# A change to a kernel

A Trainium2 kernel in raw Bass. Each change is traced through the code before it is run; then its result is given, and at the end why.

## The kernel

This version passes the check below. Parts that the changes do not touch are left out, as marked.

~~~python
from contextlib import ExitStack
import numpy as np
import concourse.bass as bass
from concourse import mybir
ALU = mybir.AluOpType
ACT = mybir.ActivationFunctionType
AX = mybir.AxisListType
F32 = mybir.dt.float32
F16 = mybir.dt.float16
BF16 = mybir.dt.bfloat16
# ... lines 11 to 16 stand in the diff
W_EPS = 1e-6
ROUTED_SCALE = 1.8
BUFS = 4
# ... lines 20 to 30 stand in the diff
    C = H // P
    n_tok = NT * P
    NB = ctx.shape[0]
# ... lines 34 to 41 stand in the diff
        def sb(name, shape, dt=F32):
            return es.enter_context(nc.sbuf_tensor(name, shape, dt))
        def sem(name):
            return es.enter_context(nc.semaphore(name))
        bank = [es.enter_context(nc.psum_tensor(f"bank{i}", [P, 512], F32)) for i in range(8)]
        W_COLS = (L0.S + L0.E) * L0.stride
        arena = sb("arena", [P, W_COLS])
        x_sb = sb("x_sb", [P, NT, H])
        xn = sb("xn", [P, NT, H])
        ident = sb("ident", [P, P])
        ident16 = sb("ident16", [P, P], BF16)
        tri16 = sb("tri16", [P, P], BF16)
        tri_in16 = sb("tri_in16", [P, P], BF16)
        ones16 = sb("ones16", [P, P], BF16)
# ... lines 56 to 62 stand in the diff
        rb0 = sb("rb0", [P, L0.E])
        rw1 = sb("rw1", [P, C, L1.E])
        xg = sb("xg", [P, BUFS, H])
        xT = sb("xT", [P, 2, C, P])
        sg = sb("sg", [P, 2, 2 * L0.J])
        up = sb("up", [P, 2, 2 * L0.J])
# ... lines 69 to 75 stand in the diff
        nt = sb("nt", [P, NT])
        rstd = sb("rstd", [P, NT])
        amc = sb("amc", [P, 16])
        amx = sb("amx", [P, 16])
# ... lines 80 to 84 left out
        dq = sb("dq", [P, NT, C, C])
        small = {L0.name: {}, L1.name: {}}
        def routed(name, shape_of, dt=F32, rows=P):
            flat = sb(name, [rows, max(int(np.prod(shape_of(L))) for L in (L0, L1))], dt)
            for L in (L0, L1):
                shape = shape_of(L)
                v = flat[:, 0:int(np.prod(shape))]
                small[L.name][name] = v.rearrange("p (t k) -> p t k", t=shape[0]) if len(shape) == 2 else v
        routed("lg", lambda L: (NT, L.E))
        routed("m16", lambda L: (NT, L.E), BF16)
        for n in ("top", "idxf"):
            routed(n, lambda L: (NT, 8))
        routed("idx", lambda L: (NT, 8), U32)
# ... lines 98 to 113 stand in the diff
        LATE = 4
        late0 = (W_COLS // L0.stride - LATE) * L0.stride
        at = late0
        v_c, at = part(at, NB * C * H)
        c_c, at = part(at, NB * C * H)
        wq, at = part(at, NB * C * H // 2)
# ... lines 120 to 125 stand in the diff
        RS = {}
        for L, at in ((L0, late0), (L1, L1_SCRATCH_AT)):
            d = {}
            n = NT * L.K * L.E
            d["oh"], at0 = part(at, n)
            d["pr"], at0 = part(at0, n)
            d["base"], at0 = part(at0, NT * L.E)
            d["pos1"], at = part(at, NT * L.K * P // 2)
            d["til1"], at = part(at, NT * L.K * L.tiles // 2)
            at = max(at, at0)
            last = -(-(W_COLS - at) // L0.stride)
            d["xT"], at = part(at, NT * H)
            d["last"] = last
            d["xT"] = d["xT"].rearrange("p (t c m) -> p t c m", t=NT, c=C)
            d["oh"] = d["oh"].rearrange("p (t k e) -> p t k e", t=NT, k=L.K)
            d["pr"] = d["pr"].rearrange("p (t k e) -> p t k e", t=NT, k=L.K)
            d["base"] = d["base"].rearrange("p (t e) -> p t e", t=NT)
# ... lines 143 to 163 left out
        for L in (L0, L1):
# ... lines 165 to 167 left out
        xn_d = {L.name: nc.dram_tensor(L.name + "_xn", (n_tok, H), F32, kind="Internal").ap() for L in (L0, L1)}
        ys_d = {L.name: nc.dram_tensor(L.name + "_ys", (L.tiles * P, H), F32, kind="Internal").ap() for L in (L0, L1)}
# ... lines 170 to 174 left out
        w_shared, w_early, w_late, w1_in = sem("w_shared"), sem("w_early"), sem("w_late"), sem("w1_in")
# ... lines 176 to 180 left out
            sem(n) for n in ("c_mag", "wq_ready", "xq_ready", "xqT_done", "xqT_sb", "xp_done", "x1_ready"))
        rows_back = [sem(f"rows_back{t}") for t in range(NT)]
        rows_in = {L0.name: 16 * L0.K, L1.name: 16 * (L0.K + L1.K)}
        M = {}
# ... lines 185 to 191 stand in the diff
            m["early"] = {n: sem(f"{L.name}_early_{n}") for n in
                          "g_done evacuated h_ready ht_done hT_copied d_done y_copied added".split()}
            m["after"] = {n: sem(f"{L.name}_after_{n}") for n in
                          "g_done evacuated h_ready ht_done hT_copied d_done added".split()}
            M[L.name] = m
        x2_ready, s_done, nm_ready, p_raw, p_ready, tp_done, pT_ready, av_done, x3_ready = (
            sem(n) for n in ("x2_ready", "s_done", "nm_ready", "p_raw", "p_ready", "tp_done", "pT_ready", "av_done", "x3_ready"))
        inv_ready, att_ready = sem("inv_ready"), sem("att_ready")
# ... lines 200 to 211 stand in the diff
        early_work = {n: every[n][:n_early[n]] for n in every}
        after_work = {n: every[n][n_early[n]:] for n in every}
        def inverse_deviation(engine, link, tiles, scale):
            a, b = tiles[0], tiles[-1] + 1
            h, r, w = ve[:, a:b], rstd[:, a:b], nt[:, a:b]
            link(engine.tensor_scalar(h, mv[:, a:b, 1], LN_EPS, -0.5 / scale ** 2, ALU.add, ALU.mult))
            link(engine.tensor_scalar(r.bitcast(I32), h.bitcast(I32), -0.5, float(0x5F3759DF - 2 ** 30 - 2 ** 22),
                                      ALU.mult, ALU.add))
            for _ in range(3):
                link(engine.tensor_tensor(w, h, r, ALU.mult))
                link(engine.tensor_tensor(w, w, r, ALU.mult))
                if engine is nc.vector:
                    link(engine.scalar_tensor_tensor(out=r, in0=w, scalar=1.5, in1=r, op0=ALU.add, op1=ALU.mult))
                else:
                    link(engine.tensor_scalar(w, w, 1.5, None, ALU.add))
                    link(engine.tensor_tensor(r, w, r, ALU.mult))
        by_pool = {5: ((4, 5), SCALE), 12: ((0, 1), 1.0), 14: ((6, 7), SCALE), 20: ((2, 3), 1.0), 28: ((4, 5), 1.0)}
        @block.sync
        def _(sp):
            for t in range(0, NT, 2):
                sp.dma_start(x_sb[:, t:t + 2, :], x[t:t + 2].rearrange("t p h -> p t h")).then_inc(batch_in[t // 2], 16)
            n0 = L0.S + L0.E
            def experts(L, a, b, w_gu, w_dn, done):
                w = arena[:, a * L.stride:b * L.stride].rearrange("p (e c) -> p e c", c=L.stride)
                sp.dma_start(w[:, :, 0:L.gu], w_gu[:, a:b, :]).then_inc(done, 16)
                sp.dma_start(w[0:L.J, :, L.gu:L.stride], w_dn[:, a:b, :]).then_inc(done, 16)
            def store_xn(L):
                m = M[L.name]
                sp.wait_ge(m["xn_ready"], NT)
# ... lines 241 to 252 stand in the diff
            experts(L0, 0, L0.S, w_gu0, w_dn0, w_shared)
            for i, a in enumerate(range(L0.S, n0 - LATE, EARLY)):
                if i == 2:
                    sp.wait_ge(xq_ready, 2)
                experts(L0, a, min(a + EARLY, n0 - LATE), w_gu0, w_dn0, w_early)
            store_xn(L0)
            last = RS["m0"]["last"]
            sp.wait_ge(M["m0"]["table"], 1)
            experts(L0, n0 - LATE, n0 - last, w_gu0, w_dn0, w_late)
            sp.wait_ge(M["m0"]["early"]["g_done"], n_early["m0"])
            sp.wait_ge(M["m0"]["after"]["g_done"], n_mid["m0"])
            experts(L0, n0 - last, n0, w_gu0, w_dn0, w_late)
            store_tiles(L0)
            sp.wait_ge(M["m0"]["d_done"], L0.tiles)
            for b in range(NB):
                sp.dma_start(k_sb[:, 2 * b:2 * b + 2, :], ctx[b].rearrange("(k p) n -> p k n", p=P)).then_inc(kv_in[b], 16)
                sp.dma_start(vT[:, b], ctxT[b].rearrange("(k p) n -> p k n", p=P)).then_inc(kv_in[b], 16)
            for t in range(NT):
                sp.wait_ge(rows_back[t], rows_in["m0"])
# ... lines 272 to 276 left out
            for t in range(NT):
                sp.wait_ge(out_ready, t + 1)
                sp.dma_start(out[t], x_sb[:, t, :]).then_inc(stored, 16)
            sp.wait_ge(stored, 16 * NT)
        @block.gpsimd
        def _(pool):
            step = [0]
            def link(ins):
                step[0] += 1
                ins.then_inc(pool_step, 1)
                pool.wait_ge(pool_step, step[0])
            link(nc.gpsimd.memset(ident[:], 0.0))
            link(nc.gpsimd.memset(ident16[:], 0.0))
            link(nc.gpsimd.memset(ones16[:], 1.0))
            link(nc.gpsimd.memset(ones32[:], 1.0))
            for i in (ident, ident16):
                nc.gpsimd.affine_select(out=i[:], in_=i[:], compare_op=ALU.not_equal, fill=1.0, base=0,
                                        pattern=[[-1, P]], channel_multiplier=1).then_inc(consts, 1)
            nc.gpsimd.affine_select(out=tri16[:], in_=ones16[:], compare_op=ALU.is_gt, fill=0.0, base=0,
# ... lines 296 to 302 stand in the diff
            pool.wait_ge(c_mag, 1)
            link(nc.gpsimd.tensor_tensor(v_c, v_c, c_c, ALU.add))
            nc.gpsimd.tensor_tensor(wq.rearrange("p b k n -> p (b k n)"), v_c, c_c, ALU.subtract).then_inc(wq_ready, 1)
            def early_shared(L):
                q, work = M[L.name]["early"], early_work[L.name]
                for n in range(len(work) + 1):
                    if n < len(work):
                        pool.wait_ge(q["evacuated"], n + 1)
                        if n >= 2:
                            pool.wait_ge(q["ht_done"], n - 1)
                        nc.gpsimd.tensor_tensor(hh[:, n % 2, 0:2 * L.J], sg[:, n % 2, 0:2 * L.J], up[:, n % 2, 0:2 * L.J],
                                                ALU.mult).then_inc(q["h_ready"], 1)
                    if n >= 1:
                        t = work[n - 1][1]
                        pool.wait_ge(q["y_copied"], n)
                        nc.gpsimd.tensor_tensor(x_sb[:, t, :], x_sb[:, t, :], ysb[:, (n - 1) % 2, :],
                                                ALU.add).then_inc(q["added"], 1)
            def gathers(L):
# ... lines 321 to 338 stand in the diff
                    pool.wait_ge(m["y_stored"][b], 16 * (L.tiles // BUFS))
                for t in range(NT):
                    for k in range(L.K):
                        nc.gpsimd.indirect_dma_start(
                            out=back_rows[L.name][:, t, k, :], out_offset=None, in_=ys_d[L.name],
                            in_offset=bass.IndirectOffsetOnAxis(ap=d["back"][:, t, k:k + 1], axis=0)
# ... lines 345 to 348 left out
            for i, g in enumerate(sorted(by_pool)):
                pool.wait_ge(stats_ready, i + 1)
                inverse_deviation(nc.gpsimd, link, *by_pool[g])
                pool.sem_inc(rstd_ready, 1)
            early_shared(L1)
            gathers(L1)
            gather_back(L1)
        @block.scalar
        def _(act):
            act.dma_start(v_c.rearrange("p (b k n) -> p b k n", b=NB, k=C),
                          ctxT.rearrange("b (k p) n -> p b k n", p=P)).then_inc(ctxT_in, 16)
            act.dma_start(rw0[:], router_w0).then_inc(small_in, 16)
            act.dma_start(rb0[:], router_b0.to_broadcast([P, L0.E])).then_inc(small_in, 16)
            act.dma_start(rw1[:], router_w1).then_inc(small_in, 16)
            act.dma_start(gamma_sb[:], gamma.to_broadcast([P, 1])).then_inc(small_in, 16)
            for i in range(2):
                act.wait_ge(xqT_done, i + 1)
                nc.scalar.activation(xqT[:, 4 * i:4 * i + 4].rearrange("p t k m -> p (t k m)"),
                                     bank[i][:].bitcast(BF16), ACT.Copy).then_inc(xqT_sb, 1)
            def router_copies(L, pairs):
                m = M[L.name]
                for i in pairs:
                    act.wait_ge(m["rt_T"], i + 1)
                    nc.scalar.activation(RS[L.name]["xT"][:, 2 * i:2 * i + 2].rearrange("p t c m -> p (t c m)"),
                                         bank[i % 2][:], ACT.Copy).then_inc(m["rt_Tsb"], 1)
            def hT_out(L, q, n):
                act.wait_ge(q["ht_done"], n + 1)
                if n >= 2:
                    act.wait_ge(q["d_done"], n - 1)
                nc.scalar.activation(hT[0:L.J, n % 2].rearrange("p a m -> p (a m)"), bank[6][0:L.J, 0:2 * P],
                                     ACT.Copy).then_inc(q["hT_copied"], 1)
            def early_shared(L):
                q, J2, N = M[L.name]["early"], 2 * L.J, len(early_work[L.name])
                for n in range(N + 1):
                    if n >= 1:
                        hT_out(L, q, n - 1)
                    if n < N:
                        act.wait_ge(q["g_done"], n + 1)
                        if n >= 2:
                            act.wait_ge(q["h_ready"], n - 1)
                        nc.scalar.activation(sg[:, n % 2, 0:J2], bank[4 + n % 2][:, 0:J2], ACT.Silu)
                        nc.scalar.activation(up[:, n % 2, 0:J2], bank[4 + n % 2][:, J2:2 * J2],
                                             ACT.Copy).then_inc(q["evacuated"], 1)
                    if n >= 1:
                        act.wait_ge(q["d_done"], n)
                        if n >= 3:
                            act.wait_ge(q["added"], n - 2)
                        nc.scalar.activation(ysb[:, (n - 1) % 2, :], bank[7][:, 0:H], ACT.Copy).then_inc(q["y_copied"], 1)
            def after_shared(L, a, b):
                q, J2 = M[L.name]["after"], 2 * L.J
                for n in range(a, b + 1):
                    if n > a:
                        hT_out(L, q, n - 1)
                    if n < b:
                        act.wait_ge(q["g_done"], n + 1)
                        if n >= 2:
                            act.wait_ge(q["h_ready"], n - 1)
# ... lines 406 to 434 stand in the diff
            def softmax_exp(g):
                act.wait_ge(nm_ready, g + 1)
                if g >= 4:
# ... lines 438 to 441 left out
            def pT_copy(g):
# ... lines 443 to 445 left out
                nc.scalar.activation(pT_sb[:, g % (2 * HPT)].rearrange("p k q -> p (k q)"), bank[4 + g % 2][:],
                                     ACT.Copy).then_inc(pT_ready, 1)
            for g in range(3):
                softmax_exp(g)
            for g in range(nheads):
                pT_copy(g)
                if g == nheads - 1:
                    router_copies(L1, [0])
                if g + 3 < nheads:
                    softmax_exp(g + 3)
            router_copies(L1, range(1, NT // 2))
            act.wait_ge(M["m1"]["exp_in"], 1)
# ... lines 458 to 463 stand in the diff
        def _(dve):
            step = [0]
            def link(ins):
                step[0] += 1
                ins.then_inc(dve_step, 1)
                dve.wait_ge(dve_step, step[0])
            V = nc.vector
            def statistics(tiles, arrived=None):
                for t in tiles:
                    if arrived is not None and t % 2 == 0:
# ... lines 474 to 501 left out
            V.tensor_scalar(diag[0:16, :], ident[0:16, 0:16], col16[0:16, :], None, ALU.mult).then_inc(diag_ready, 1)
# ... lines 503 to 539 left out
            def routing(L):
                m, d, r = M[L.name], small[L.name], RS[L.name]
                E, K = L.E, L.K
# ... lines 543 to 550 left out
                    link(V.tensor_reduce(d["s1"][:], d["lg"][:], AX.X, ALU.max))
# ... lines 552 to 554 left out
                    link(V.tensor_reduce(d["s2"][:], d["lg"][:], AX.X, ALU.add))
# ... lines 556 to 561 left out
                for t in range(NT):
                    ins = V.max_index(d["idx"][:, t, :], d["top"][:, t, :], d["lg"][:, t, :])
                link(ins)
                link(V.tensor_copy(d["idxf"][:], d["idx"][:]))
                link(V.tensor_tensor(r["oh"], iota_e[:, 0:E].unsqueeze(1).unsqueeze(1).broadcast_to([P, NT, K, E]),
                                     d["idxf"][:, :, 0:K].unsqueeze(3).broadcast_to([P, NT, K, E]), ALU.is_equal))
                with nc.allow_low_precision(reason="sums of at most one 1"):
                    V.tensor_reduce(d["m16"][:], r["oh"].rearrange("p t k e -> p t e k"), AX.X,
                                    ALU.add).then_inc(m["mask"], 1)
                if L is L0:
                    V.tensor_tensor(d["rw"][:], d["top"][:, :, 0:K], d["top"][:, :, 0:1].broadcast_to([P, NT, K]),
                                    ALU.subtract).then_inc(m["exp_in"], 1)
                else:
                    V.tensor_copy(d["rw"][:], d["top"][:, :, 0:K])
                dve.wait_ge(m["counts"], 1)
                link(V.tensor_copy(d["cnt"][0:E, :], bank[3][0:E, 0:1]))
                link(V.tensor_scalar(d["junk"][0:E, :], thr[0:E, :], d["cnt"][0:E, :], None, ALU.is_lt, ALU.add,
                                     accum_out=d["ntc"][0:E, :]))
# ... lines 580 to 588 stand in the diff
                link(V.tensor_reduce(d["slotf"][:], r["pr"], AX.X, ALU.add))
                V.tensor_copy(d["back"][:], d["slotf"][:])
                link(V.tensor_copy(d["sloti"][:], d["slotf"][:]))
# ... lines 592 to 595 left out
                link(V.tensor_tensor(r["til1"], iota16[:, 0:L.tiles].unsqueeze(1).broadcast_to([P, NT * K, L.tiles]),
                                     d["tf"][:].rearrange("p t k -> p (t k)").unsqueeze(2).broadcast_to([P, NT * K, L.tiles]),
                                     ALU.is_equal))
                for t in range(NT):
                    w = r["til1"][:, t * K:(t + 1) * K, :]
                    V.tensor_scalar(w, w, tokid[:, t:t + 1], None, ALU.mult)
                    for k in range(K):
# ... lines 603 to 609 stand in the diff
                V.tensor_copy(d["tab"][:], bank[0][:, 0:L.tiles]).then_inc(m["table"], 1)
            def after_shared(L, a, b, last=False):
                q, J2, work = M[L.name]["after"], 2 * L.J, after_work[L.name]
                for n in range(a, b + 1):
                    if n < b:
                        dve.wait_ge(q["evacuated"], n + 1)
                        if n >= 2:
                            dve.wait_ge(q["ht_done"], n - 1)
                        V.tensor_tensor(hh[:, n % 2, 0:J2], sg[:, n % 2, 0:J2], bank[4 + n % 2][:, J2:2 * J2],
                                        ALU.mult).then_inc(q["h_ready"], 1)
                    if n > a:
                        t = work[n - 1][1]
                        dve.wait_ge(q["d_done"], n)
                        V.tensor_tensor(x_sb[:, t, :], x_sb[:, t, :], bank[7][:, 0:H], ALU.add).then_inc(q["added"], 1)
                        if last and work[n - 1][0] == L.S - 1:
# ... lines 625 to 659 stand in the diff
                for k in range(L.K):
                    ins = V.scalar_tensor_tensor(out=x_sb[:, t, :], in0=rows[:, t, k, :], scalar=d["rw"][:, t, k:k + 1],
                                                 in1=x_sb[:, t, :], op0=ALU.mult, op1=ALU.add)
                    if k < L.K - 1:
                        link(ins)
                ins.then_inc(ready, 1)
# ... lines 666 to 671 stand in the diff
            link(V.tensor_reduce(d["s2"][:], d["rw"][:], AX.X, ALU.add))
            link(V.reciprocal(d["s2"][:], d["s2"][:]))
            link(V.tensor_scalar(d["s2"][:], d["s2"][:], ROUTED_SCALE, None, ALU.mult))
            link(V.tensor_tensor(d["rw"][:], d["rw"][:], d["s2"][:].unsqueeze(2).broadcast_to([P, NT, L0.K]), ALU.mult))
# ... lines 676 to 681 left out
            def tile_out(t):
# ... lines 683 to 685 left out
                V.scalar_tensor_tensor(out=att_sb, in0=bank[6][:, 0:H], scalar=gamma_sb[:], in1=inv_sb,
                                       op0=ALU.mult, op1=ALU.mult).then_inc(att_ready, 1)
# ... lines 688 to 693 left out
            dve.wait_ge(M["m0"]["early"]["added"], n_early["m0"])
            dve.wait_ge(M["m0"]["after"]["added"], n_mid["m0"])
# ... lines 696 to 715 left out
            for g in range(nheads):
# ... lines 717 to 721 left out
                if g - 3 in by_pool:
# ... lines 723 to 726 left out
                    else:
                        normalise(group_tiles, M["m1"]["xn_ready"])
# ... lines 729 to 733 left out
                    dve.wait_ge(x3_ready, t + 1)
            tile_out(NT - 1)
            dve.wait_ge(x3_ready, NT)
# ... lines 737 to 742 stand in the diff
        @block.tensor
        def _(pe):
            T = nc.tensor
            pe.wait_ge(consts, 8)
            pe.wait_ge(amc_ready, 1)
            T.transpose(bank[2][0:16, 0:P], amc[:], ident[:]).then_inc(amcT_done, 1)
            pe.wait_ge(diag_ready, 1)
            T.matmul(bank[3][:, 0:16], ones32[0:16, :], diag[0:16, :], start=True, stop=True).then_inc(amb_done, 1)
            for i in range(2):
                pe.wait_ge(xq_ready, i + 1)
                b16 = bank[i][:].bitcast(BF16)
                for a in range(8):
                    ins = T.transpose(b16[:, a * P:(a + 1) * P], qx[:, (8 * i + a) * P:(8 * i + a + 1) * P], ident16[:])
# ... lines 756 to 765 left out
            def shared_steps(L, part, a, b, start, end):
                q = M[L.name][part]
                work = (early_work if part == "early" else after_work)[L.name]
                J2 = 2 * L.J
                for n in range(start, end):
                    if n > a:
                        pe.wait_ge(q["h_ready"], n)
                        if n >= 2:
                            pe.wait_ge(q["hT_copied"], n - 1)
# ... lines 775 to 777 left out
                        ins.then_inc(q["ht_done"], 1)
                    if n < b:
                        i, t = work[n]
                        if n >= 2:
                            pe.wait_ge(q["evacuated"], n - 1)
                            pe.wait_ge(q["h_ready"], n - 1)
# ... lines 784 to 787 left out
                        ins.then_inc(q["g_done"], 1)
                    if n > a:
                        pe.wait_ge(q["hT_copied"], n)
                        if n >= 2:
                            pe.wait_ge(q["y_copied" if part == "early" else "added"], n - 1)
                        elif part == "after":
                            pe.wait_ge(M[L.name]["early"]["y_copied"], n_early[L.name])
# ... lines 795 to 798 left out
                        ins.then_inc(q["d_done"], 1)
            def turn_rows(L, i):
# ... lines 801 to 808 left out
                ins.then_inc(m["rt_T"], 1)
            def routing(L, rw, w_in, turned=0):
                m, d, r = M[L.name], small[L.name], RS[L.name]
                E, K = L.E, L.K
                for i in range(turned, 2):
                    turn_rows(L, i)
                for i in range(NT // 2):
# ... lines 816 to 818 left out
                    for t in (2 * i, 2 * i + 1):
                        o = bank[2][:, t * E:(t + 1) * E]
                        for c in range(C):
                            ins = T.matmul(o, r["xT"][:, t, c, :], rw[:, c, :], start=(c == 0), stop=(c == C - 1))
                        ins.then_inc(m["logits"], 1)
                N = n_early[L.name]
                pe.wait_ge(*w_in)
                shared_steps(L, "early", 0, N, 0, 1)
                pe.wait_ge(m["mask"], 1)
                for t in range(NT):
                    ins = T.matmul(bank[3][0:E, 0:1], d["m16"][:, t, :], ones16[:, 0:1], start=(t == 0), stop=(t == NT - 1))
                ins.then_inc(m["counts"], 1)
                T.matmul(bank[2][:, 0:NT * E], tri16[:], d["m16"][:].rearrange("p t e -> p (t e)"), start=True, stop=False,
                         skip_group_check=True)
                for t in range(NT - 1):
                    n = NT - 1 - t
                    T.matmul(bank[2][:, (t + 1) * E:NT * E], ones16[:],
                             d["m16"][:, t:t + 1, :].broadcast_to([P, n, E]), start=False, stop=(t == NT - 2),
                             skip_group_check=True)
                pe.wait_ge(m["ntiles"], 1)
# ... lines 839 to 845 stand in the diff
                    pe.wait_ge(m["onehots"], a + 1)
                    ins = T.matmul(bank[0][:, 0:L.tiles], r["pos1"][:, a, :], r["til1"][:, a, :], start=(a == 0),
                                   stop=(a == NT * K - 1))
                ins.then_inc(m["tokens"], 1)
                shared_steps(L, "after", 0, n_mid[L.name], 0, n_mid[L.name] + 1)
            def tiles(L):
# ... lines 852 to 910 stand in the diff
            pe.wait_ge(w_late, 64)
            tiles(L0)
            def scores(p):
# ... lines 914 to 918 left out
                for q in range(2):
                    for g in (2 * p, 2 * p + 1):
                        rows = slice(g % HPT * HEAD, (g % HPT + 1) * HEAD)
                        ins = T.matmul(bank[g % 4][:, q * H:(q + 1) * H], xn[rows, t, q * P:(q + 1) * P], k_sb[rows, t, :],
                                       start=True, stop=True, tile_position=(g % HPT * HEAD, 0))
# ... lines 924 to 934 left out
            def values(t):
# ... lines 936 to 938 left out
                for k in range(2):
                    for h in range(HPT):
                        rows = slice(h * HEAD, (h + 1) * HEAD)
# ... lines 942 to 944 left out
                for k in range(2):
                    for h in range(HPT):
                        rows = slice(h * HEAD, (h + 1) * HEAD)
# ... lines 948 to 965 left out
            shared_steps(L1, "after", n_mid["m1"], len(after_work["m1"]), n_mid["m1"], len(after_work["m1"]) + 1)
def kernel(**inputs):
# ... lines 968 to 974 left out
    def experts(gate, up, down):
        e, i, h = gate.shape
        gu = np.concatenate([gate, up], axis=1).transpose(2, 0, 1).reshape(h // P, P, e, 2 * i).transpose(1, 2, 0, 3)
# ... lines 978 to 988 left out
    H = x.shape[2]
# ... lines 990 to 1002 left out
~~~

## The check

Each version is built for the chip and then run in the instruction-level simulator with its race detector on. The run must end, and the outputs must be finite and agree with the reference within bounds. A version can fail by a data race, a semaphore race, a deadlock, NaN or inf, wrong values, a read of memory that it has not written, or a refusal by the build. The simulator fills memory that was never written with NaN and refuses most reads of bytes that still belong to an earlier tile.

## Change 1, to the kernel above

~~~diff
--- before.py
+++ after.py
@@ -11,6 +11,7 @@
 I32 = mybir.dt.int32
 U32 = mybir.dt.uint32
 P = 128
+BLOCK = 64
 LN_EPS = 1e-5
 FP8_MAX = 448.0
 ACT_EPS = 1e-4
@@ -20,11 +21,11 @@
 EARLY = 9
 HEAD = 32
 class Moe:
-    def __init__(self, name, E, K, half, shared, n_tok, unroll):
+    def __init__(self, name, E, K, half, shared, n_tok):
         self.name, self.E, self.K, self.J, self.S = name, E, K, half, shared
-        most = (n_tok * K + (P - 1) * E) // P
-        self.unroll = unroll
-        self.tiles = -(-most // unroll) * unroll
+        most = (n_tok * K + (BLOCK - 1) * E) // BLOCK
+        self.tiles = -(-most // 2)
+        self.blocks = 2 * self.tiles
         self.gu = 2 * 2 * 2 * half
 def mk_xattn_ffn(nc, x, ctx, ctxT, router_w0, router_b0, w_gu0, w_dn0, gamma, router_w1, w_gu1, w_dn1, out):
     NT, _, H = x.shape
@@ -34,8 +35,8 @@
     HPT = P // HEAD
     nheads = NT * HPT
     SCALE = float(HEAD) ** -0.5
-    L0 = Moe("m0", router_w0.shape[2], 4, w_dn0.shape[0], 1, n_tok, 16)
-    L1 = Moe("m1", router_w1.shape[2], 2, w_dn1.shape[0], 2, n_tok, 8)
+    L0 = Moe("m0", router_w0.shape[2], 4, w_dn0.shape[0], 1, n_tok)
+    L1 = Moe("m1", router_w1.shape[2], 2, w_dn1.shape[0], 2, n_tok)
     for L in (L0, L1):
         L.stride = L.gu + 2 * H
     with ExitStack() as es:
@@ -56,7 +57,7 @@
         ones32 = sb("ones32", [P, P])
         iota16 = sb("iota16", [P, P], F16)
         iota_e = sb("iota_e", [P, L0.E])
-        thr = sb("thr", [P, NT])
+        thr = sb("thr", [P, n_tok // BLOCK])
         tokid = sb("tokid", [P, NT])
         gamma_sb = sb("gamma_sb", [P, 1])
         rw0 = sb("rw0", [P, C, L0.E])
@@ -69,7 +70,6 @@
         hh = sb("hh", [P, 2, 2 * L0.J])
         hT = sb("hT", [P, 2, 2, P])
         ysb = sb("ysb", [P, BUFS, H])
-        gidx = sb("gidx", [P, BUFS], U32)
         st = sb("st", [P, NT, 6])
         mv = sb("mv", [P, NT, 2])
         ve = sb("ve", [P, NT])
@@ -98,16 +98,17 @@
         for n, dt in (("rw", F32), ("slotf", F32), ("tf", F32), ("pf", F32), ("sloti", I32), ("ti", I32), ("pi", I32),
                       ("back", U32)):
             routed(n, lambda L: (NT, L.K), dt)
-        for n in ("s1", "s2", "junk"):
+        for n in ("s1", "s2"):
             routed(n, lambda L: (NT,))
+        routed("junk", lambda L: (n_tok // BLOCK,))
         for n in ("cnt", "ntc", "endc"):
             routed(n, lambda L: (1,))
         routed("ntr", lambda L: (P,), BF16)
-        routed("cmp", lambda L: (L.tiles,), BF16)
+        routed("cmp", lambda L: (L.blocks,), BF16)
         routed("startb", lambda L: (L.E,))
         routed("tab", lambda L: (L.tiles,), U32)
-        routed("te", lambda L: (L.tiles,), rows=1)
-        routed("etab", lambda L: (L.tiles,), I32, rows=1)
+        routed("te", lambda L: (L.blocks,), rows=1)
+        routed("etab", lambda L: (L.blocks,), I32, rows=1)
         nm = sb("att_nm", [P, 4, 2])
         def part(at, cols):
             return arena[:, at:at + cols], at + cols
@@ -120,6 +121,9 @@
         assert at <= W_COLS
         wq = wq.bitcast(BF16).rearrange("p (b k n) -> p b k n", b=NB, k=C)
         v_x = xn[:].rearrange("p t h -> p (t h)")
+        second = {L.name: (v_x[:, 0:2 * L.gu].rearrange("p (b w) -> p b w", b=2), v_x[0:L.J, 2 * L.gu:2 * L.gu + 2 * H])
+                  for L in (L0, L1)}
+        assert all(2 * L.gu + 2 * H <= NT * H for L in (L0, L1))
         qx = ysb[:].rearrange("p s h -> p (s h)").bitcast(BF16)
         xqT = xg[:].rearrange("p s h -> p (s h)").bitcast(BF16).rearrange("p (t k m) -> p t k m", t=NT, k=C)
         L1_SCRATCH_AT, BACK_AT = 24000, 30000
@@ -185,7 +189,7 @@
         for L in (L0, L1):
             m = {n: sem(f"{L.name}_{n}") for n in (
                 "xn_ready xn_stored rt_T rt_Tsb logits exp_in exp_out mask counts ntiles starts "
-                "cmp owner table_e onehots tokens table idx_col idx_seen t_done xT_copied g_done "
+                "cmp owner table_e onehots tokens table t_done xT_copied gu_second dn_second g_done "
                 "sg_ready h_ready ht_done hT_copied d_done y_copied ").split()}
             m["xg_in"] = [sem(f"{L.name}_xg_in{i}") for i in range(BUFS)]
             m["y_stored"] = [sem(f"{L.name}_y_stored{i}") for i in range(BUFS)]
@@ -200,12 +204,6 @@
         stats_ready, rstd_ready = sem("stats_ready"), sem("rstd_ready")
         out_ready, stored = sem("out_ready"), sem("stored")
         block = es.enter_context(nc.Block())
-        def turns(eng, L, turn):
-            n = L.tiles // L.unroll
-            turn(0, 0, True, False)
-            with eng.Fori(1, n - 1) as g:
-                turn(g * L.unroll, g, False, False)
-            turn((n - 1) * L.unroll, n - 1, False, True)
         every = {L.name: [(i, t) for i in range(L.S) for t in range(NT)] for L in (L0, L1)}
         n_early = {"m0": 5, "m1": 2}
         n_mid = {"m0": 3, "m1": 3}
@@ -241,12 +239,9 @@
                 sp.dma_start(xn_d[L.name].rearrange("(t p) h -> p t h", p=P), xn[:]).then_inc(m["xn_stored"], 16)
             def store_tiles(L):
                 m = M[L.name]
-                def turn(base, group, first, last):
-                    for j in range(L.unroll):
-                        sp.wait_ge(m["y_copied"], base + j + 1)
-                        b = j % BUFS
-                        sp.dma_start(ys_d[L.name][bass.ds((base + j) * P, P), :], ysb[:, b, :]).then_inc(m["y_stored"][b], 16)
-                turns(sp, L, turn)
+                for s in range(L.tiles):
+                    sp.wait_ge(m["y_copied"], s + 1)
+                    sp.dma_start(ys_d[L.name][s * P:(s + 1) * P, :], ysb[:, s % BUFS, :]).then_inc(m["y_stored"][s % BUFS], 16)
                 for b in range(BUFS):
                     sp.wait_ge(m["y_stored"][b], 16 * (L.tiles // BUFS))
             sp.wait_ge(ctxT_in, 16)
@@ -296,7 +291,7 @@
                                     pattern=[[1, P]], channel_multiplier=-1).then_inc(consts, 1)
             nc.gpsimd.affine_select(out=tri_in16[:], in_=ones16[:], compare_op=ALU.is_ge, fill=0.0, base=0,
                                     pattern=[[1, P]], channel_multiplier=-1).then_inc(consts, 1)
-            for buf, pattern, rows in ((iota16, [[1, P]], 0), (iota_e, [[1, L0.E]], 0), (thr, [[P, NT]], 0),
+            for buf, pattern, rows in ((iota16, [[1, P]], 0), (iota_e, [[1, L0.E]], 0), (thr, [[BLOCK, n_tok // BLOCK]], 0),
                                        (tokid, [[P, NT]], 1)):
                 nc.gpsimd.iota(buf[:], pattern, base=0, channel_multiplier=rows,
                                allow_small_or_imprecise_dtypes=True).then_inc(consts, 1)
@@ -321,18 +316,13 @@
                 m, d = M[L.name], small[L.name]
                 pool.wait_ge(m["xn_stored"], 16)
                 pool.wait_ge(m["table"], 1)
-                def turn(base, group, first, last):
-                    for j in range(L.unroll):
-                        s, b = base + j, j % BUFS
-                        if not first or j >= BUFS:
-                            pool.wait_ge(m["t_done"], s - BUFS + 1)
-                        nc.gpsimd.tensor_copy(gidx[:, b:b + 1], d["tab"][:, bass.ds(s, 1)]).then_inc(m["idx_col"], 1)
-                        pool.wait_ge(m["idx_col"], s + 1)
-                        pool.sem_inc(m["idx_seen"], 1)
-                        nc.gpsimd.indirect_dma_start(
-                            out=xg[:, b, :], out_offset=None, in_=xn_d[L.name],
-                            in_offset=bass.IndirectOffsetOnAxis(ap=gidx[:, b:b + 1], axis=0)).then_inc(m["xg_in"][b], 16)
-                turns(pool, L, turn)
+                for s in range(L.tiles):
+                    b = s % BUFS
+                    if s >= BUFS:
+                        pool.wait_ge(m["t_done"], s - BUFS + 1)
+                    nc.gpsimd.indirect_dma_start(
+                        out=xg[:, b, :], out_offset=None, in_=xn_d[L.name],
+                        in_offset=bass.IndirectOffsetOnAxis(ap=d["tab"][:, s:s + 1], axis=0)).then_inc(m["xg_in"][b], 16)
             def gather_back(L):
                 m, d = M[L.name], small[L.name]
                 for b in range(BUFS):
@@ -406,29 +396,38 @@
                         nc.scalar.activation(sg[:, n % 2, 0:J2], bank[4 + n % 2][:, 0:J2],
                                              ACT.Silu).then_inc(q["evacuated"], 1)
             def tiles(L):
-                m = M[L.name]
-                def xT_copy(s, j, early):
+                m, d = M[L.name], small[L.name]
+                top = (L.S + L.E - 1) * L.stride
+                def gu_second(s):
+                    off = act.value_load(d["etab"][0:1, 2 * s + 1:2 * s + 2], min_val=0, max_val=top)
+                    if s >= 2:
+                        act.wait_ge(m["g_done"], s - 1)
+                    nc.scalar.activation(second[L.name][0][:, s % 2, :], arena[:, bass.ds(off, L.gu)],
+                                         ACT.Copy).then_inc(m["gu_second"], 1)
+                def xT_copy(s):
                     act.wait_ge(m["t_done"], s + 1)
-                    if not early:
+                    if s >= 2:
                         act.wait_ge(m["g_done"], s - 1)
-                    nc.scalar.activation(xT[:, j % 2].rearrange("p c m -> p (c m)"), bank[j % 2][:, 0:H],
+                    nc.scalar.activation(xT[:, s % 2].rearrange("p c m -> p (c m)"), bank[s % 2][:, 0:H],
                                          ACT.Copy).then_inc(m["xT_copied"], 1)
-                def turn(base, group, first, last):
-                    if first:
-                        xT_copy(0, 0, True)
-                    for j in range(L.unroll):
-                        s = base + j
-                        if not (last and j == L.unroll - 1):
-                            xT_copy(s + 1, j + 1, first and j + 1 < 2)
-                        act.wait_ge(m["g_done"], s + 1)
-                        if not first or j >= 2:
-                            act.wait_ge(m["h_ready"], s - 1)
-                        nc.scalar.activation(sg[:, j % 2, 0:2 * L.J], bank[2 + j % 2][:, 0:2 * L.J],
-                                             ACT.Silu).then_inc(m["sg_ready"], 1)
-                turns(act, L, turn)
+                act.wait_ge(m["xn_stored"], 16)
+                act.wait_ge(m["table_e"], 1)
+                gu_second(0)
+                xT_copy(0)
+                for s in range(L.tiles):
+                    if s + 1 < L.tiles:
+                        gu_second(s + 1)
+                        xT_copy(s + 1)
+                    act.wait_ge(m["g_done"], s + 1)
+                    if s >= 2:
+                        act.wait_ge(m["h_ready"], s - 1)
+                    nc.scalar.activation(sg[:, s % 2, 0:2 * L.J], bank[2 + s % 2][:, 0:2 * L.J],
+                                         ACT.Silu).then_inc(m["sg_ready"], 1)
             router_copies(L0, range(NT // 2))
             early_shared(L0)
             after_shared(L0, 0, n_mid["m0"])
+            act.wait_ge(w_early, 32 * -(-(L0.E - LATE) // EARLY))
+            act.wait_ge(w_late, 64)
             tiles(L0)
             act.wait_ge(M["m0"]["exp_in"], 1)
             nc.scalar.activation(small["m0"]["rw"][:], small["m0"]["rw"][:], ACT.Exp).then_inc(M["m0"]["exp_out"], 1)
@@ -458,6 +457,7 @@
             nc.scalar.activation(small["m1"]["lg"][:], small["m1"]["lg"][:], ACT.Exp).then_inc(M["m1"]["exp_out"], 1)
             early_shared(L1)
             after_shared(L1, 0, n_mid["m1"])
+            act.wait_ge(w1_in, 96)
             tiles(L1)
             after_shared(L1, n_mid["m1"], len(after_work["m1"]))
         @block.vector
@@ -580,9 +580,9 @@
                 V.tensor_scalar(d["ntr"][0:E, :], ones16[0:E, :], d["ntc"][0:E, :], None, ALU.mult).then_inc(m["ntiles"], 1)
                 dve.wait_ge(m["starts"], 1)
                 link(V.tensor_copy(d["endc"][0:E, :], bank[3][0:E, 8:9]))
-                V.tensor_scalar(d["cmp"][0:E, :], iota16[0:E, 0:L.tiles], d["endc"][0:E, :], None,
+                V.tensor_scalar(d["cmp"][0:E, :], iota16[0:E, 0:L.blocks], d["endc"][0:E, :], None,
                                 ALU.is_ge).then_inc(m["cmp"], 1)
-                link(V.tensor_scalar(d["startb"][:], bank[3][:, 16:16 + E], float(P), None, ALU.mult))
+                link(V.tensor_scalar(d["startb"][:], bank[3][:, 16:16 + E], float(BLOCK), None, ALU.mult))
                 link(V.tensor_tensor(r["base"], bank[2][:, 0:NT * E].rearrange("p (t e) -> p t e", t=NT),
                                      d["startb"][:].unsqueeze(1).broadcast_to([P, NT, E]), ALU.add))
                 link(V.tensor_tensor(r["pr"], r["oh"], r["base"].unsqueeze(2).broadcast_to([P, NT, K, E]), ALU.mult))
@@ -603,7 +603,7 @@
                         V.tensor_scalar(r["pos1"][:, t * K + k, :], iota16[:], d["pf"][:, t, k:k + 1], None,
                                         ALU.is_equal).then_inc(m["onehots"], 1)
                 dve.wait_ge(m["owner"], 1)
-                link(V.tensor_scalar(d["te"][:], bank[1][0:1, 0:L.tiles], float(E - 1), None, ALU.min))
+                link(V.tensor_scalar(d["te"][:], bank[1][0:1, 0:L.blocks], float(E - 1), None, ALU.min))
                 V.tensor_scalar(d["etab"][:], d["te"][:], float(L.S), float(L.stride), ALU.add,
                                 ALU.mult).then_inc(m["table_e"], 1)
                 dve.wait_ge(m["tokens"], 1)
@@ -625,35 +625,42 @@
                             dve.wait_ge(q["added"], n)
                             combine(L, t, out_ready)
             def tiles(L):
-                m = M[L.name]
+                m, d = M[L.name], small[L.name]
                 J2 = 2 * L.J
-                def ht_copy(s, j, early):
+                top = (L.S + L.E - 1) * L.stride
+                def dn_second(s):
+                    off = dve.value_load(d["etab"][0:1, 2 * s + 1:2 * s + 2], min_val=0, max_val=top)
+                    if s >= 1:
+                        dve.wait_ge(m["d_done"], s)
+                    V.tensor_copy(second[L.name][1], arena[0:L.J, bass.ds(off + L.gu, 2 * H)]).then_inc(m["dn_second"], 1)
+                def ht_copy(s):
                     dve.wait_ge(m["ht_done"], s + 1)
-                    if not early:
+                    if s >= 2:
                         dve.wait_ge(m["d_done"], s - 1)
-                    V.tensor_copy(hT[0:L.J, j % 2].rearrange("p a m -> p (a m)"),
-                                  bank[4 + j % 2][0:L.J, 0:2 * P]).then_inc(m["hT_copied"], 1)
-                def y_copy(s, j, first, group):
+                    V.tensor_copy(hT[0:L.J, s % 2].rearrange("p a m -> p (a m)"),
+                                  bank[4 + s % 2][0:L.J, 0:2 * P]).then_inc(m["hT_copied"], 1)
+                def y_copy(s):
                     dve.wait_ge(m["d_done"], s + 1)
-                    if not first or j >= BUFS:
-                        dve.wait_ge(m["y_stored"][j % BUFS], 16 * (group * (L.unroll // BUFS) + j // BUFS))
-                    V.tensor_copy(ysb[:, j % BUFS, :], bank[6 + j % 2][:, 0:H]).then_inc(m["y_copied"], 1)
-                def turn(base, group, first, last):
-                    for j in range(L.unroll):
-                        s = base + j
-                        if not (first and j == 0):
-                            ht_copy(s - 1, j - 1, first and j - 1 < 2)
-                        dve.wait_ge(m["sg_ready"], s + 1)
-                        if not first or j >= 2:
-                            dve.wait_ge(m["ht_done"], s - 1)
-                        V.tensor_tensor(hh[:, j % 2, 0:J2], sg[:, j % 2, 0:J2], bank[2 + j % 2][:, J2:2 * J2],
-                                        ALU.mult).then_inc(m["h_ready"], 1)
-                        if not (first and j == 0):
-                            y_copy(s - 1, j - 1, first, group)
-                    if last:
-                        ht_copy(base + L.unroll - 1, L.unroll - 1, False)
-                        y_copy(base + L.unroll - 1, L.unroll - 1, False, group)
-                turns(dve, L, turn)
+                    if s >= BUFS:
+                        dve.wait_ge(m["y_stored"][s % BUFS], 16 * (s // BUFS))
+                    V.tensor_copy(ysb[:, s % BUFS, :], bank[6 + s % 2][:, 0:H]).then_inc(m["y_copied"], 1)
+                dve.wait_ge(m["xn_stored"], 16)
+                dve.wait_ge(m["rt_T"], NT // 2)
+                dve.wait_ge(m["table_e"], 1)
+                dve.wait_ge(m["early"]["added"], n_early[L.name])
+                for s in range(L.tiles):
+                    if s >= 1:
+                        ht_copy(s - 1)
+                    dve.wait_ge(m["sg_ready"], s + 1)
+                    if s >= 2:
+                        dve.wait_ge(m["ht_done"], s - 1)
+                    V.tensor_tensor(hh[:, s % 2, 0:J2], sg[:, s % 2, 0:J2], bank[2 + s % 2][:, J2:2 * J2],
+                                    ALU.mult).then_inc(m["h_ready"], 1)
+                    if s >= 1:
+                        y_copy(s - 1)
+                    dn_second(s)
+                ht_copy(L.tiles - 1)
+                y_copy(L.tiles - 1)
             def combine(L, t, ready):
                 m, d, rows = M[L.name], small[L.name], back_rows[L.name]
                 dve.wait_ge(rows_back[t], rows_in[L.name])
@@ -666,6 +673,8 @@
             layernorm(range(NT), M["m0"]["xn_ready"])
             routing(L0)
             after_shared(L0, 0, n_mid["m0"])
+            dve.wait_ge(w_early, 32 * -(-(L0.E - LATE) // EARLY))
+            dve.wait_ge(w_late, 64)
             tiles(L0)
             d = small["m0"]
             dve.wait_ge(M["m0"]["exp_out"], 1)
@@ -737,6 +746,7 @@
             layernorm([NT - 2, NT - 1], M["m1"]["xn_ready"])
             routing(L1)
             after_shared(L1, 0, n_mid["m1"])
+            dve.wait_ge(w1_in, 96)
             tiles(L1)
             dve.wait_ge(M["m1"]["early"]["added"], n_early["m1"])
             after_shared(L1, n_mid["m1"], len(after_work["m1"]), True)
@@ -839,7 +849,7 @@
                 T.matmul(bank[3][:, 16:16 + E], d["ntr"][0:E, :], tri16[0:E, 0:E], start=True, stop=True)
                 T.matmul(bank[3][0:E, 8:9], tri_in16[0:E, 0:E], d["ntr"][0:E, 0:1], start=True, stop=True).then_inc(m["starts"], 1)
                 pe.wait_ge(m["cmp"], 1)
-                T.matmul(bank[1][0:1, 0:L.tiles], ones16[0:E, 0:1], d["cmp"][0:E, :], start=True,
+                T.matmul(bank[1][0:1, 0:L.blocks], ones16[0:E, 0:1], d["cmp"][0:E, :], start=True,
                          stop=True).then_inc(m["owner"], 1)
                 shared_steps(L, "early", 0, N, 1, N + 1)
                 for a in range(NT * K):
@@ -852,59 +862,63 @@
                 m, d = M[L.name], small[L.name]
                 J2 = 2 * L.J
                 top = (L.S + L.E - 1) * L.stride
+                gu2, dn2 = second[L.name]
                 pe.wait_ge(m["table_e"], 1)
                 def weights_of(s):
-                    return pe.value_load(d["etab"][0:1, bass.ds(s, 1)], min_val=0, max_val=top)
-                def turn_in(s, j, group, early):
-                    pe.wait_ge(m["xg_in"][j % BUFS], 16 * (group * (L.unroll // BUFS) + j // BUFS + 1))
-                    if not early:
+                    return pe.value_load(d["etab"][0:1, 2 * s:2 * s + 1], min_val=0, max_val=top)
+                def turn_in(s):
+                    pe.wait_ge(m["xg_in"][s % BUFS], 16 * (s // BUFS + 1))
+                    if s >= 2:
                         pe.wait_ge(m["xT_copied"], s - 1)
                     for c in range(C):
-                        ins = T.transpose(bank[j % 2][:, c * P:(c + 1) * P], xg[:, j % BUFS, c * P:(c + 1) * P], ident[:])
+                        ins = T.transpose(bank[s % 2][:, c * P:(c + 1) * P], xg[:, s % BUFS, c * P:(c + 1) * P], ident[:])
                     ins.then_inc(m["t_done"], 1)
-                def gate_up(j, c, off):
-                    return T.matmul(bank[2 + j % 2][:, 0:2 * J2], xT[:, j % 2, c, :],
-                                    arena[:, bass.ds(off + c * 2 * J2, 2 * J2)], start=(c == 0), stop=(c == C - 1))
-                def turn_h(s, j, early):
+                def gate_up(s, c, off):
+                    cols = slice(c * 2 * J2, (c + 1) * 2 * J2)
+                    T.matmul(bank[2 + s % 2][0:BLOCK, 0:2 * J2], xT[:, s % 2, c, 0:BLOCK],
+                             arena[:, bass.ds(off + c * 2 * J2, 2 * J2)], start=(c == 0), stop=(c == C - 1),
+                             tile_position=(0, 0))
+                    return T.matmul(bank[2 + s % 2][BLOCK:P, 0:2 * J2], xT[:, s % 2, c, BLOCK:P], gu2[:, s % 2, cols],
+                                    start=(c == 0), stop=(c == C - 1), tile_position=(0, BLOCK))
+                def turn_h(s):
                     pe.wait_ge(m["h_ready"], s + 1)
-                    if not early:
+                    if s >= 2:
                         pe.wait_ge(m["hT_copied"], s - 1)
                     for a in range(2):
-                        ins = T.transpose(bank[4 + j % 2][0:L.J, a * P:(a + 1) * P], hh[:, j % 2, a * L.J:(a + 1) * L.J],
+                        ins = T.transpose(bank[4 + s % 2][0:L.J, a * P:(a + 1) * P], hh[:, s % 2, a * L.J:(a + 1) * L.J],
                                           ident[:])
                     ins.then_inc(m["ht_done"], 1)
-                def down(s, j, off, early):
+                def down(s, off):
                     pe.wait_ge(m["hT_copied"], s + 1)
-                    if not early:
+                    pe.wait_ge(m["dn_second"], s + 1)
+                    if s >= 2:
                         pe.wait_ge(m["y_copied"], s - 1)
                     for a in range(2):
-                        ins = T.matmul(bank[6 + j % 2][:, 0:H], hT[0:L.J, j % 2, a, :],
-                                       arena[0:L.J, bass.ds(off + L.gu + a * H, H)], start=(a == 0), stop=(a == 1))
+                        T.matmul(bank[6 + s % 2][0:BLOCK, 0:H], hT[0:L.J, s % 2, a, 0:BLOCK],
+                                 arena[0:L.J, bass.ds(off + L.gu + a * H, H)], start=(a == 0), stop=(a == 1),
+                                 tile_position=(0, 0))
+                        ins = T.matmul(bank[6 + s % 2][BLOCK:P, 0:H], hT[0:L.J, s % 2, a, BLOCK:P], dn2[:, a * H:(a + 1) * H],
+                                       start=(a == 0), stop=(a == 1), tile_position=(0, BLOCK))
                     ins.then_inc(m["d_done"], 1)
-                def turn(base, group, first, last):
-                    before = None if first else weights_of(base - 1)
-                    off = weights_of(base)
-                    for j in range(L.unroll):
-                        s = base + j
-                        early = first and j < 2
-                        pe.wait_ge(m["xT_copied"], s + 1)
-                        if not early:
-                            pe.wait_ge(m["h_ready"], s - 1)
-                        gate_up(j, 0, off)
-                        if before is not None:
-                            turn_h(s - 1, j - 1, first and j - 1 < 2)
-                        if not (last and j == L.unroll - 1):
-                            turn_in(s + 1, j + 1, group, first and j + 1 < 2)
-                        gate_up(j, 1, off).then_inc(m["g_done"], 1)
-                        after = weights_of(s + 1) if j + 1 < L.unroll else None
-                        if before is not None:
-                            down(s - 1, j - 1, before, first and j - 1 < 2)
-                        before, off = off, after
-                    if last:
-                        turn_h(base + L.unroll - 1, L.unroll - 1, False)
-                        down(base + L.unroll - 1, L.unroll - 1, before, False)
-                turn_in(0, 0, 0, True)
-                turns(pe, L, turn)
+                turn_in(0)
+                before, off = None, weights_of(0)
+                for s in range(L.tiles):
+                    pe.wait_ge(m["xT_copied"], s + 1)
+                    pe.wait_ge(m["gu_second"], s + 1)
+                    if s >= 2:
+                        pe.wait_ge(m["h_ready"], s - 1)
+                    gate_up(s, 0, off)
+                    if s >= 1:
+                        turn_h(s - 1)
+                    if s + 1 < L.tiles:
+                        turn_in(s + 1)
+                    gate_up(s, 1, off).then_inc(m["g_done"], 1)
+                    after = weights_of(s + 1) if s + 1 < L.tiles else None
+                    if s >= 1:
+                        down(s - 1, before)
+                    before, off = off, after
+                turn_h(L.tiles - 1)
+                down(L.tiles - 1, before)
             pe.wait_ge(small_in, 64)
             routing(L0, rw0, (w_shared, 32))
             pe.wait_ge(w_early, 32 * -(-(L0.E - LATE) // EARLY))
~~~

### Trace

1. The hunks, in diff order.
 - `BLOCK = 64`. `Moe` drops `unroll`; `tiles` is recomputed and `blocks = 2 * tiles` added.
 - `thr` and `junk` get n_tok // BLOCK columns; `gidx` goes; `cmp`, `te`, `etab` get `blocks` columns.
 - `second` views `xn` as gu2 (two slots) and dn2 (one slot).
 - Semaphores `idx_col`, `idx_seen` go; `gu_second`, `dn_second` come; `turns` goes.
 - SP stores and Pool gathers are unrolled, and the gather's offset is a column of `tab`.
 - ACT and DVE tiles copy the second block's weights from `arena`, behind new waits.
 - `startb` is scaled by 64. The owner matmul spans `blocks`. PE splits each tile into two column tiles of banks 2, 3, 6, 7.

2. Shapes. `xqT[:, 4 * i:4 * i + 4]` for i in 0..1 gives NT = 8; a bank holding two tiles of H gives H = 256, C = 2, n_tok = 1024. E and J come from the inputs and are not printed. Taking E = 32 and L0.J = 96 as a trial: gu = 768, stride = 1280, and 2·768 + 512 = 2048 = NT·H, so the new assert holds exactly. A larger J would trip that assert. As a consistency check, the old scratch ended at 2048 + 1024 + 2048 = 5120 = LATE · 1280, so the trial fits the passing layout exactly.

3. Is the block count enough? The padded count is at most floor((4096 + 63·32)/64) = 95. Then `tiles` = 48, `blocks` = 96, within the 128 columns of `iota16` and one bank. L1 at the same E gives 63, 32 and 64. E = 8, 16 or 64 also gives multiples of BUFS = 4 (36, 40, 64; L1 20, 24, 48), so `16 * (L.tiles // BUFS)` covers every store.

4. Routing values. One expert holds at most 1024 rows, so 16 thresholds 0, 64, ... count its blocks, at most 16, exact in BF16. `startb` times 64 plus rank gives a row; two blocks fill one 128-row tile, so block 2s is rows 0–63 of tile s and 2s+1 is rows 64–127. `etab` is read at 2s by PE and 2s+1 by ACT and DVE, which matches. Splitting a slot into tile and position lies in lines left out; a 128-row tile is unchanged.

5. Scratch of L0. `til1` shrinks to 32·48/2 = 768 columns, so `at` = late0 + 2816 and `last` = ceil(2304/1280) = 2; before it was ceil(2048/1280) = 2. The first late load covers late0..+2560, below `xT` at +2816, and still follows `table`. Two `experts` calls give 64 on `w_late`. This closes.

6. Does the second copy overwrite live `xn`? Readers are the `xn_stored` DMA and the router transposes. ACT waits `xn_stored` and, in `router_copies`, every `rt_T` (the L1 copies run all pairs too). DVE waits `xn_stored` and `rt_T` at NT // 2. At the end DVE's last `y_copy` waits `d_done` = tiles, behind PE's reads and PE's waits on both copies, so later DVE writes of `xn` are ordered.

7. Are the weights in `arena` when ACT and DVE read them? Before L0: `w_early` at 32·ceil(28/9) = 128 and `w_late` 64, matching the loads. Before L1: `w1_in` 96; the loads behind it are left out. Does a later load overrun a reader? SP waits `d_done` = 48, and PE's `down` passed `gu_second` and `dn_second`, so both copies have finished. `gather_back` follows `y_stored`, behind the same chain.

8. Slot hazards of gu2. `gu_second(s)` writes slot s % 2. For s = 2 it waits `g_done` ≥ 1, tile 0 finished; for s = 47, ≥ 46, tile 45 finished. PE waits `gu_second` ≥ s + 1 before `gate_up(s, 0, off)`. dn2 has one slot: `dn_second(s)` waits `d_done` ≥ s, and `down(s)` waits `dn_second` ≥ s + 1. Both close.

9. Could the single dn2 slot make a cycle? At s = 1, PE issues gate_up(1,0), turn_h(0), turn_in(2), gate_up(1,1), then down(0), which needs `hT_copied` 1 and `dn_second` 1. DVE did dn_second(0) in trip 0 with no `d_done` wait, and ht_copy(0) opens trip 1. DVE then waits `sg_ready` 2, which ACT gives after `g_done` 2, posted before down(0). ACT on the way needs `t_done` 3, from turn_in(2), which needs `h_ready` 1 through turn_h(0); trip 0 gave it. Middle trip 20 has the same order. At s = 47 there is no turn_in; the tail turn_h(47) and down(47) meet ht_copy(47) and dn_second(47), the last thing in DVE's loop. No cycle.

10. PSUM. In bank 2 or 3, rows 0:64 and 64:128 form two groups interleaved over c. The Trainium skill's PSUM page states that a start matmul clears bits over the bank only in the quadrants it writes, so quadrants 0–1 and 2–3 stay independent, and that different column tiles may write one bank together. `tile_position=(0, BLOCK)` agrees with output partition 64 and operands starting at partition 0. Down has K = J rows from partition 0, both operands alike. Silu then reads all 128 rows after `g_done`, attached to the second half's last matmul; matmuls complete in order, by the TensorE page. Bank reuse keeps `h_ready` s − 1 and `y_copied` s − 1.

11. Gathers and stores. For s = 4 Pool waits `t_done` 1, so slot 0 was read, and `xg_in[0]` had reached 16 before the next increment. `tab` columns come from DVE before `table`, which Pool awaits; the offset form matches `gather_back`. `y_copy(4)` waits `y_stored[0]` ≥ 16. One transfer per semaphore is in flight. The removed `idx_col` waits guarded only `gidx`.

12. Build side. PE made 16 + 17 + 17 and, in L1, 8 + 9 + 9 `value_load` calls before; at the trial E it makes 48 + 32 now, and ACT and DVE make as many. How long a register stays held is not shown; the PE count is nearly unchanged. `dve.value_load` and `act.value_load` wait on `table_e`, and offsets stay within `top`. New copies are fp32 SBUF to SBUF at partition 0, written regions only: down rows 0:J are what the load fills.

13. Weighing. No fault followed to an end. The riskiest new access is the overwrite of `xn` by the weight copies, closed by `act.wait_ge(m["xn_stored"], 16)`, `dve.wait_ge(m["rt_T"], NT // 2)` and PE's waits on the two new semaphores. What remains is builder handling of unrolled register loads and of interleaved column groups. The forecast is that the version passes.

Verdict before the run: it passes the check (chance of passing: 75 in 100).

### Result

The version passed the check. It also gave the right result on a Trainium2 chip.

## Why change 1 passed

A near version failed with a data race:

~~~text
RaceCondition: Single-core race (core 0)
WRITE(ysb) without proper synchronization with prior op READ(ysb) which is Pool instruction #29, but this WRITE is only synchronized with Pool instructions through #27.
Prior Instruction I-311 :  PL TensorTensor wait:S[m0_early_y_copied]>=5 out=[dt.float32@x_sb_set+1024:[[2048, 128], [1, 256]]] in=[dt.float32@x_sb_set+1024:[[2048, 128], [1, 256]], dt.float32@ysb_set:[[1024, 128], [1, 256]]] op=AluOpType.add  update:S[m0_early_added]++1
Current Instruction I-3061 : DVE TensorCopy wait:S[m0_d_done]>=1 out=[dt.float32@ysb_set:[[1024, 128], [1, 256]]] in=[dt.float32@bank6_set:[[512, 128], [1, 256]]]  update:S[m0_y_copied]++1
~~~

From that version to this one:

~~~diff
--- before.py
+++ after.py
@@ -648,4 +648,5 @@
                 dve.wait_ge(m["rt_T"], NT // 2)
                 dve.wait_ge(m["table_e"], 1)
+                dve.wait_ge(m["early"]["added"], n_early[L.name])
                 for s in range(L.tiles):
                     if s >= 1:
~~~

The easiest break is `ysb` changing owner. Pool's `early_shared` reads `ysb[:, (n - 1) % 2, :]`; with `n_early` 5 for m0, the fifth add reads slot 0. DVE's first `y_copy` writes slot 0 too, after only `d_done` 1.

Before the change, `pool.wait_ge(m["idx_col"], s + 1)` stood ahead of each gather, on a Pool `tensor_copy` queued behind the add. Both use all partitions, and the Trainium skill's GPSIMD page says each core starts an instruction only after its share of the previous one. So `xg_in`, then `t_done`, likely carried that completion through to DVE. The change removes the copy and its wait. The gather can now be issued while the add still runs, and nothing on the way to DVE's first `ysb` write waits for the add.

`dve.wait_ge(m["early"]["added"], n_early[L.name])`, ahead of DVE's tile loop, closes this. The near version differs by that line alone. Its message names the pair: I-311 waits `S[m0_early_y_copied]>=5`, reads `ysb` and increments `m0_early_added`; I-3061 waits `S[m0_d_done]>=1` and writes `ysb`, synchronised with Pool only through #27, short of #29.

The rule, from the message: a write must be ordered after the earlier read's completion. The failing near version shows that an issued gather does not supply this.

The trace in hindsight. The forecast was right, but no step reached the `ysb` handover, so the forecast rested on an incomplete audit. Step 11 is false: "The removed `idx_col` waits guarded only `gidx`". They also ordered Pool's fifth early add before the first `ysb` write; the added wait on `early` `added` replaces that. Step 13 ranks `xn` riskiest and omits `ysb`. Step 6 is incomplete in "Readers are the `xn_stored` DMA and the router transposes": `scores` reads `xn[rows, t, ...]` too.

Steps 2, 3, 5 and 7 rested on trial values of E and J; the message's strides 2048 and 1024 agree with NT = 8, H = 256, but J and E stay unprinted. The pass settles step 12's doubt about register loads; the chip result supports step 10's interleaved column groups.

To carry over. When a change removes a Pool instruction and its completion wait, check which earlier Pool reads that wait also ordered, especially of a buffer that another engine writes next; an indirect DMA issued after them does not show that they have completed.
